# A change to a kernel

A Trainium2 kernel in raw Bass. Each change is traced through the code before it is run; then its result is given, and at the end why.

## The reference

~~~python
import numpy as np
import jax
import jax.numpy as jnp
def _softmax(x, axis=-1):
    return jax.nn.softmax(x, axis=axis)
def _gelu(x):
    return jax.nn.gelu(x, approximate=True)
def _silu(x):
    return jax.nn.silu(x)
def _sigmoid(x):
    return jax.nn.sigmoid(x)
def _layernorm(x, axis=-1, eps=1e-05):
    m = jnp.mean(x, axis=axis, keepdims=True)
    v = jnp.var(x, axis=axis, keepdims=True)
    return (x - m) / jnp.sqrt(v + eps)
def _scatter_add(tgt, idx, src, axis=0):
    return tgt.at[idx].add(src)
def _segment_sum(src, seg, n):
    return jax.ops.segment_sum(src, seg, n)
kernel_name = 'mk_adj_preln_d1_adj_r2_eeea70'
def setup_inputs(seed: int=0):
    np.random.seed(seed)
    _w = jnp.asarray
    def _rec_inputs():
        import jax
        import jax.numpy as jnp
        _gk = jax.random.key(seed)
        x = -0.0005207 + 1.001 * jax.random.normal(jax.random.fold_in(_gk, 1), (4096, 128), jnp.float32)
        _a = jax.random.bernoulli(jax.random.fold_in(_gk, 2), 0.00195312, (4096, 4096))
        adj = _a.astype(jnp.int32)
        return (x, adj)
    x, adj = _rec_inputs()
    def _L0_gnn_setup():
        import jax, jax.numpy as jnp
        import numpy as np
        ALPHA = 0.2
        MASK_VAL = -9000000000000000.0
        key = jax.random.key(seed)
        k1, k2, k3, k4 = jax.random.split(key, 4)
        N, Fin, Fout = (4096, 128, 128)
        h = jax.random.normal(k1, (N, Fin), dtype=jnp.float32)
        adj = jax.random.randint(k2, (N, N), 0, 2, dtype=jnp.int32)
        W = jax.random.normal(k3, (Fin, Fout), dtype=jnp.float32) * 0.06
        a = jax.random.normal(k4, (2 * Fout, 1), dtype=jnp.float32) * 0.06
        return {'h': h, 'adj': adj, 'W': W, 'a': a}
    _L0_gnn_all = _L0_gnn_setup()
    _L0_gnn_in = {k: v for k, v in _L0_gnn_all.items() if k in ('W', 'a')}
    del _L0_gnn_all
    return {'x': x, 'adj': adj, 'L0_gnn_W': _L0_gnn_in['W'], 'L0_gnn_a': _L0_gnn_in['a']}
def reference(x, adj, L0_gnn_W, L0_gnn_a):
    import jax
    import jax.numpy as jnp
    def _L0_gnn_ref(h, adj, W, a):
        import jax, jax.numpy as jnp
        import numpy as np
        ALPHA = 0.2
        MASK_VAL = -9000000000000000.0
        Fout = W.shape[1]
        Wh = h @ W
        a1, a2 = (a[:Fout, 0], a[Fout:, 0])
        e = (Wh @ a1)[:, None] + (Wh @ a2)[None, :]
        e = jnp.where(e > 0, e, ALPHA * e)
        e = jnp.where(adj > 0, e, MASK_VAL)
        attention = jax.nn.softmax(e, axis=1)
        h_prime = attention @ Wh
        return jax.nn.elu(h_prime)
    h = jnp.maximum(_layernorm(x, axis=-1), 0.0)
    x = x + _L0_gnn_ref(h, adj, L0_gnn_W, L0_gnn_a)
    return x
_drawn_inputs = setup_inputs
def setup_inputs(seed=0):
    import zlib
    import numpy as np
    out = dict(_drawn_inputs(seed))
    spreads = {}
    factors = {}
    for name, (base, spread) in spreads.items():
        noise = np.random.default_rng([zlib.crc32(name.encode()), seed]).standard_normal(out[name].shape)
        drawn = base * np.exp(spread * noise) if base else spread * noise
        out[name] = jnp.asarray(drawn.astype(out[name].dtype))
    for name, factor in factors.items():
        out[name] = (out[name] * factor).astype(out[name].dtype)
    return out
~~~

## The kernel

This version passes the check below. Parts that the changes do not touch are left out, as marked.

~~~python
from contextlib import ExitStack
import math
import concourse.bass as bass
from concourse import mybir
ALU = mybir.AluOpType
ACT = mybir.ActivationFunctionType
AX = mybir.AxisListType
F32 = mybir.dt.float32
F16 = mybir.dt.float16
BF16 = mybir.dt.bfloat16
I32 = mybir.dt.int32
U32 = mybir.dt.uint32
U8 = mybir.dt.uint8
P = 128
BT = 4
BLOCK = BT * P
CT = 2 * BT
CHUNK = CT * P
EPS = 1e-5
ALPHA = 0.2
B = 1.0 - ALPHA
LOG_WEIGHT = 7.5 * math.log(2.0)
LOG_VALUE = 10.0 * math.log(2.0)
SEED = 2.0 ** -50
WEIGHT_RANGE = (0.6, 60000.0)
VALUE_SQUARES = 60000.0 ** 2
VALUE_RMS = 4.0
MASKED = 9e15
RING = 4
WORDS = 4
PT = 3
def bass_graph_attention(nc: bass.Bass, x: bass.AP, adj: bass.AP, w: bass.AP, a: bass.AP, out: bass.AP):
    N, F = x.shape
    T = N // P
    NB = N // BLOCK
    G = NB // 2
    C = N // CHUNK
    U = NB
    V = F + 1
    W2 = F + 2
    VP = 160
    LO, HI = 0, 1
    BANKS = ((0, 3), (3, 6), (6, 8))
    assert F == P and w.shape == (F, F) and N == 4096
    x_v = x.rearrange("(b p q) f -> b p q f", p=P, q=BT)
    out_v = out.rearrange("(c b p q) f -> c p b q f", b=2, p=P, q=BT)
    adj_v = adj.rearrange("(c b p q) (u j) -> c b u p q j", b=2, p=P, q=BT, j=BLOCK)
    adj_rows_v = adj.rearrange("(b p q) j -> b p q j", p=P, q=BT)
    out_rows_v = out.rearrange("(b p q) f -> b p q f", p=P, q=BT)
    with ExitStack() as ctx:
        def sb(name, shape, dt):
            return ctx.enter_context(nc.sbuf_tensor(name, shape, dt))
        def ps(name, shape, dt):
            return ctx.enter_context(nc.psum_tensor(name, shape, dt))
        def sem(name):
            return ctx.enter_context(nc.semaphore(name))
        x_sb = sb("x_sb", [P, T, F], F32)
        raw = sb("raw", [P, RING, CT, BLOCK], I32)
        mask = sb("mask", [P, RING, CT, BLOCK], U8)
        words = sb("words", [P, WORDS, CHUNK], F32)
        g_row = sb("g_row", [P, N], F32)
        val = sb("val", [P, T, 2, VP], F16)
        wh_sb = sb("wh_sb", [P, T, W2], F32)
        h_t = sb("h_t", [P, 4, BLOCK], F32)
        hn = sb("hn", [P, 2, BT, F], F32)
        v32 = sb("v32", [P, 2, CT, F], F32)
        num = sb("num", [P, CT, V], F32)
        hp = sb("hp", [P, CT, F], F32)
# ... lines 69 to 74 left out
        ident_b = sb("ident_b", [P, P], BF16)
# ... lines 76 to 88 left out
        gq_word = sb("gq_word", [P, 2, T], F32)
# ... lines 90 to 98 left out
        general = sb("general", [1, 1], I32)
        slot = [raw[:, s].rearrange("p t j -> p (t j)") for s in range(RING)]
        adj_rows = slot[1]
        score = slot[2].bitcast(F32)
        keep = slot[3].bitcast(F32)
        weights_t = keep.rearrange("p (t i) -> p t i", i=P)
        f2_row = g_row[:]
        row_max = sb("row_max", [P, 2], F32)
        row_sum = sb("row_sum", [P, 2], F32)
        x_tile, res_tile, hp_tile, pos_tile, neg_tile = hn[:, 0, 0], hn[:, 0, 1], hn[:, 0, 2], hn[:, 0, 3], hn[:, 1, 0]
        acc = ps("acc", [P, 4, 512], F32)
        mask_t = ps("mask_t", [P, 2, 2, 512], F32)
        aux = acc[:, 3, :]
        words_h = words[:].bitcast(F16).rearrange("p s (i e) -> p s i e", e=2)
        gq_word_h = gq_word[:].bitcast(F16).rearrange("p u (t e) -> p u t e", e=2)
        mask_pairs = mask[:].bitcast(BF16).rearrange("p s t (j h) -> p s t j h", h=2)
        maskt_pairs = mask_t[:].bitcast(BF16)
        maskt_bytes = mask_t[:].bitcast(U8).rearrange("p s h (i e) -> p s h i e", e=2)
        def acc_tile(t):
            return acc[:, t // PT, (t % PT) * V:(t % PT + 1) * V]
        def acc_bank(k):
            t0, t1 = BANKS[k]
            return acc[:, k, 0:(t1 - t0) * V].rearrange("p (t v) -> p t v", v=V)
        def projected(bank, n):
            return bank[:, 0:n * W2].rearrange("p (t f) -> p t f", f=W2)
        def group(g):
            return slice(g * CT, (g + 1) * CT)
        def turned_bank(b):
            return mask_t[:, 1, b % 2, :]
        x_in = [sem(f"x_in{b}") for b in range(NB)]
        w_in = sem("w_in")
        raw_in = [[sem(f"raw_in{s}_{k}") for k in range(2)] for s in range(RING)]
        first_bytes = sem("first_bytes")
        act_bytes = sem("act_bytes")
        turned = sem("turned")
        words_ready = sem("words_ready")
        words_free = sem("words_free")
        acc_done = sem("acc_done")
        acc_free = sem("acc_free")
        ident_ready = sem("ident_ready")
        consts = sem("consts")
        warm_ready = sem("warm_ready")
        dve_chain = sem("dve_chain")
        mean_in = sem("mean_in")
        var_ready = sem("var_ready")
# ... lines 144 to 180 left out
        out_done = sem("out_done")
# ... lines 182 to 192 left out
        gen_exp = sem("gen_exp")
        gen_turned = sem("gen_turned")
        gen_copied = sem("gen_copied")
        gen_prod = sem("gen_prod")
        gen_neg = sem("gen_neg")
        gen_elu = sem("gen_elu")
        gen_res = sem("gen_res")
        gen_out = sem("gen_out")
        GEN_STEPS = 10
        OUT_DMAS = C - 1 + 4
        block = ctx.enter_context(nc.Block())
        def wait_bank(engine, c, k):
            if k < 2:
                engine.wait_ge(acc_done, 2 * c + k + 1)
            else:
                engine.wait_ge(words_free, U * BT * (c + 1))
        @block.sync
        def _(sp):
            def load_x(b):
                sp.dma_start(x_sb[:, b * BT:(b + 1) * BT, :], x_v[b]).then_inc(x_in[b], 16)
            def load_raw(n, k):
                sp.dma_start(raw[:, n % RING, k * BT:(k + 1) * BT], adj_v[n // U, k, n % U]).then_inc(raw_in[n % RING][k], 16)
            for b in range(4):
                load_x(b)
            load_raw(0, 0)
            for b in range(4, 6):
                load_x(b)
            load_raw(0, 1)
            for b in range(6, NB):
                load_x(b)
            for n in range(1, C * U):
                for k in range(2):
                    if n == RING and k == 0:
                        sp.wait_ge(first_bytes, 1)
                    elif n >= RING:
                        sp.wait_ge(act_bytes, 2 * (n - RING) + k)
                    load_raw(n, k)
            last = x_sb[:, (C - 1) * CT:C * CT]
            sp.wait_ge(last_res, 1)
            sp.dma_start(out_v[C - 1, :, 0, 0:3], last[:, 0:3]).then_inc(out_done, 16)
            sp.wait_ge(last_res, 2)
            sp.dma_start(out_v[C - 1, :, 0, 3:4], last[:, 3:4]).then_inc(out_done, 16)
            sp.dma_start(out_v[C - 1, :, 1, 0:2], last[:, 4:6]).then_inc(out_done, 16)
            sp.wait_ge(last_res, 3)
            sp.dma_start(out_v[C - 1, :, 1, 2:4], last[:, 6:8]).then_inc(out_done, 16)
            sp.wait_ge(general_ready, 1)
            with sp.If(sp.value_load(general[0:1, 0:1], min_val=0, max_val=1) > 0):
                sp.wait_ge(out_done, 16 * OUT_DMAS)
                with sp.Fori(0, NB) as b:
                    with sp.Fori(0, BT) as q:
                        sp.wait_ge(gen_res, b * BT + q + 1)
                        sp.nop(nofuse=True)
                        sp.dma_start(adj_rows, adj_rows_v[bass.ds(b, 1), :, bass.ds(q, 1)].rearrange("g p q j -> (g p q) j")
                                     ).then_inc(gen_in, 16)
                        sp.dma_start(x_tile, x_v[bass.ds(b, 1), :, bass.ds(q, 1)].rearrange("g p q f -> (g p q) f")
                                     ).then_inc(gen_in, 16)
                        sp.wait_ge(gen_res, b * BT + q + 2)
                        sp.nop(nofuse=True)
                        sp.dma_start(out_rows_v[bass.ds(b, 1), :, bass.ds(q, 1)].rearrange("g p q f -> (g p q) f"), res_tile
                                     ).then_inc(gen_out, 16)
                        sp.wait_ge(gen_out, (b * BT + q + 1) * 16)
                        sp.nop(nofuse=True)
            sp.wait_ge(out_done, 16 * OUT_DMAS)
        @block.gpsimd
        def _(pool):
            nc.gpsimd.memset(ident[:], 0.0).then_inc(ident_ready, 1)
            pool.wait_ge(ident_ready, 1)
            nc.gpsimd.affine_select(out=ident[:], in_=ident[:], compare_op=ALU.not_equal, fill=1.0, base=0,
                                    pattern=[[-1, P]], channel_multiplier=1).then_inc(ident_ready, 1)
            pool.wait_ge(ident_ready, 2)
            nc.gpsimd.tensor_copy(ident_b[:], ident[:]).then_inc(ident_ready, 1)
            nc.gpsimd.memset(ones[:], 1.0)
            nc.gpsimd.memset(seed_row[:], SEED).then_inc(consts, 1)
            pool.sem_inc(hp_ready, 1)
            def inverse_deviation(i, t0, t1):
                pool.wait_ge(var_ready, i + 1)
                nc.gpsimd.tensor_tensor(half_rstd[:, t0:t1], var4[:, t0:t1], minus_half[:, 0:t1 - t0], ALU.pow).then_inc(rstd_ready, 1)
            def centre(b):
                pool.wait_ge(mean_in, b // 2 + 2)
                pool.wait_ge(ht_ps, b - 1)
                for q in range(2, BT):
                    t = b * BT + q
                    last = nc.gpsimd.tensor_scalar(hn[:, b % 2, q], x_sb[:, t], -2.0, twice[:, t:t + 1], ALU.mult, ALU.add)
                last.then_inc(hn_pool, 1)
            def weigh(g):
                pool.wait_ge(z_ready, 2)
                if g == 2:
                    pool.wait_ge(vl_first, 2)
                if g == 3:
                    pool.wait_ge(vl_ready, 1)
                nc.gpsimd.tensor_tensor(v32[:, g % 2], wh_sb[:, group(g), 0:F],
                                        dv[:, group(g)].unsqueeze(2).broadcast_to([P, CT, F]), ALU.mult).then_inc(v32_ready, 1)
                pool.wait_ge(vh_ready, g + 2)
                nc.gpsimd.tensor_tensor(val[:, group(g), 1, 0:F], v32[:, g % 2], val[:, group(g), 0, 0:F], ALU.subtract
                                        ).then_inc(vl_ready, 1)
# ... lines 288 to 296 left out
            total = v32[:, 0]
            nc.gpsimd.tensor_tensor(total, wh_sb[:, group(0), 0:F], wh_sb[:, group(1), 0:F], ALU.add).then_inc(wh_sum, 1)
            for g in range(2, G):
                pool.wait_ge(wh_sum, g - 1)
                nc.gpsimd.tensor_tensor(total, total, wh_sb[:, group(g), 0:F], ALU.add).then_inc(wh_sum, 1)
            for i, n in enumerate((4, 2, 1)):
                pool.wait_ge(wh_sum, G - 1 + i)
                nc.gpsimd.tensor_tensor(total[:, 0:n], total[:, 0:n], total[:, n:2 * n], ALU.add).then_inc(wh_sum, 1)
            def tail(c):
                pool.wait_ge(rz_ready, c + 1)
                nc.gpsimd.tensor_tensor(hp[:], num[:, :, 0:F], rz[:].unsqueeze(2).broadcast_to([P, CT, F]), ALU.mult
                                        ).then_inc(hp_ready, 1)
                pool.wait_ge(hp_ready, c + 2)
                pool.nop(nofuse=True)
                nc.gpsimd.tensor_scalar(neg[:], hp[:], 0.0, None, ALU.min).then_inc(neg_ready, 1)
                pool.wait_ge(pos_ready, c + 1)
                nc.gpsimd.tensor_tensor(hp[:], hp[:], x_sb[:, group(c)], ALU.add).then_inc(sum_ready, 1)
                pool.wait_ge(res_ready, c + 1)
            pool.wait_ge(squares_ready, G)
            for c in range(C - 1):
                tail(c)
            nc.gpsimd.tensor_scalar(hp[:], x_sb[:, (C - 1) * CT:C * CT], -1.0, None, ALU.add).then_inc(less_one, 1)
            pool.drain().then_inc(pool_done, 1)
        @block.scalar
        def _(act):
# ... lines 322 to 325 left out
            def centre(b):
                act.wait_ge(mean_in, b + 1 if b < 2 else b // 2 + 2)
                if b >= 2:
                    act.wait_ge(ht_ps, b - 1)
                for q in range(2) if b >= 2 else range(2, BT):
                    t = b * BT + q
                    last = nc.scalar.activation(hn[:, b % 2, q], x_sb[:, t], ACT.Identity, scale=-2.0, bias=twice[:, t:t + 1])
                last.then_inc(hn_act, 1)
            def rectify(b):
                act.wait_ge(ht_ps, b + 1)
                if b >= 4:
                    act.wait_ge(wh_ps, 3 * (b // 2 - 2) + 3)
                nc.scalar.activation(h_t[:, b % 4], turned_bank(b), ACT.Relu, scale=-1.0).then_inc(ht_ready, 1)
            def exponentials(g0, g1):
                act.wait_ge(wh_ready, 3 * g1)
                tt = slice(g0 * CT, g1 * CT)
                f1, f2 = (wh_sb[:, tt, F + u] for u in range(2))
                for row, f, scale, bias in ((gq[:, 0, tt], f1, -B, log_weight), (gq[:, 1, tt], f2, B, log_weight),
                                            (dv[:, tt], f2, ALPHA, log_value)):
                    nc.scalar.activation(row, f, ACT.Exp, scale=scale, bias=bias[:, 0:1]).then_inc(exps_ready, 1)
            def high_values(g, t0, t1):
                if g == 0:
                    act.wait_ge(v32_first, t1 // BT)
                else:
                    act.wait_ge(v32_ready, g)
                nc.scalar.copy(val[:, g * CT + t0:g * CT + t1, 0, 0:F], v32[:, g % 2, t0:t1]).then_inc(vh_ready, 1)
            def to_bytes(c, u, k):
                n = c * U + u
                act.wait_ge(raw_in[u % RING][k], (2 * c + u // RING + 1) * 16)
                if n >= RING:
                    act.wait_ge(turned, n - RING + 1)
                nc.scalar.activation(mask[:, u % RING, k * BT:(k + 1) * BT], raw[:, u % RING, k * BT:(k + 1) * BT], ACT.Sigmoid,
                                     scale=64.0, bias=step_bias[:, 0:1]).then_inc(act_bytes, 1)
            def row_copy(g, k):
                act.wait_ge(spread_ps, 2 * g + k + 1)
                nc.scalar.copy(g_row[:, g * CHUNK + k * 512:g * CHUNK + (k + 1) * 512], mask_t[:, 0, k, :] if g == 0 else aux
                               ).then_inc(grow_ready, 1)
            def square(g):
                if g >= 1:
                    act.wait_ge(squares_ready, g)
                nc.scalar.activation(neg[:], val[:, group(g), 0, 0:F], ACT.Square, accum_out=squares[:, g:g + 1]
                                     ).then_inc(squares_ready, 1)
            centre(0)
# ... lines 369 to 408 left out
            act.wait_ge(vh_ready, 2 + G - 1)
            for g in range(G):
                square(g)
            def tail(c):
                act.wait_ge(neg_ready, c + 1)
                nc.scalar.activation(hp[:], hp[:], ACT.Relu).then_inc(pos_ready, 1)
                nc.scalar.activation(neg[:], neg[:], ACT.Exp).then_inc(ex_ready, 1)
            def store(c):
                act.wait_ge(res_ready, c + 1)
                act.dma_start(out_v[c].rearrange("p b q f -> p b (q f)"),
                              x_sb[:, group(c)].rearrange("p (b q) f -> p b (q f)", b=2)).then_inc(out_done, 16)
            for c in range(1, C):
                for u in range(6):
                    for k in range(2):
                        to_bytes(c, u, k)
                tail(c - 1)
                for u in range(6, U):
                    for k in range(2):
                        to_bytes(c, u, k)
                store(c - 1)
            nc.scalar.activation(warm[:], warm[:], ACT.Exp).then_inc(warm_ready, 1)
            act.drain().then_inc(act_done, 1)
            for k, (t0, t1) in enumerate(BANKS):
                act.wait_ge(last_rz, k + 1)
                if k < len(BANKS) - 1:
                    for t in range(t0, t1):
                        last = nc.scalar.activation(pos[:, t], num[:, t, 0:F], ACT.Relu, scale=rz[:, t:t + 1])
                    last.then_inc(last_pos, 1)
                for t in range(t0, t1):
                    last = nc.scalar.activation(neg[:, t], num[:, t, 0:F], ACT.Exp, scale=rz[:, t:t + 1])
                last.then_inc(last_ex, 1)
            act.wait_ge(general_ready, 1)
            with act.If(act.value_load(general[0:1, 0:1], min_val=0, max_val=1) > 0):
                act.sem_inc(gen_row, 1)
                with act.Fori(0, T) as t:
                    act.wait_ge(gen_spread, t + 1)
                    nc.scalar.copy(f2_row[:, bass.ds(t * P, P)], acc[:, 1, 0:P]).then_inc(gen_row, 1)
                with act.Fori(0, T) as t:
                    act.wait_ge(gen_max, t + 1)
                    nc.scalar.activation(score, score, ACT.Exp, bias=row_max[:, 1:2], accum_out=row_sum[:, 0:1]
# ... lines 449 to 452 left out
        def _(dve):
            links = [0]
            def link(ins):
                links[0] += 1
                ins.then_inc(dve_chain, 1)
                dve.wait_ge(dve_chain, links[0])
# ... lines 459 to 463 left out
            def row_halves(b):
                dve.wait_ge(x_in[b], 16)
                for t in range(b * BT, (b + 1) * BT):
                    last = nc.vector.bn_stats(stats[:, t, :], x_sb[:, t, :])
                return last
            def moments(i, t0, t1):
                tt = slice(t0, t1)
                nc.vector.tensor_tensor(twice[:, tt], stats[:, tt, 1], stats[:, tt, 4], ALU.add).then_inc(mean_in, 1)
                link(nc.vector.tensor_tensor(apart[:, tt], stats[:, tt, 1], stats[:, tt, 4], ALU.subtract))
                nc.vector.scalar_tensor_tensor(spread_sq[:, tt], stats[:, tt, 2], F * EPS, stats[:, tt, 5], ALU.add, ALU.add)
                link(nc.vector.tensor_tensor(apart[:, tt], apart[:, tt], apart[:, tt], ALU.mult))
                nc.vector.scalar_tensor_tensor(var4[:, tt], spread_sq[:, tt], 4.0 / F, apart[:, tt], ALU.mult, ALU.add
                                               ).then_inc(var_ready, 1)
            def centre(b):
                dve.wait_ge(mean_in, b + 1)
                for q in range(2):
                    t = b * BT + q
                    last = nc.vector.tensor_scalar(hn[:, b % 2, q], x_sb[:, t], -2.0, twice[:, t:t + 1], ALU.mult, ALU.add)
                last.then_inc(hn_dve, 1)
            def keep_projected(g, k):
                t0, t1 = BANKS[k]
                tt = slice(g * CT + t0, g * CT + t1)
                dve.wait_ge(wh_ps, 3 * g + k + 1)
                dve.wait_ge(rstd_ready, g + 2 if g else 1 + (t1 > BT))
                nc.vector.tensor_tensor(wh_sb[:, tt], projected(acc[:, k, :], t1 - t0),
                                        half_rstd[:, tt].unsqueeze(2).broadcast_to([P, t1 - t0, W2]), ALU.mult).then_inc(wh_ready, 1)
            def make_words(g0, g1, exps):
                tt = slice(g0 * CT, g1 * CT)
                dve.wait_ge(exps_ready, exps - 1)
                link(nc.vector.tensor_scalar(gq_hi[:, :, tt].bitcast(U32), gq[:, :, tt].bitcast(U32), 0xFFFFE000, None,
                                             ALU.bitwise_and))
                nc.vector.tensor_copy(gq_word_h[:, :, tt, HI], gq_hi[:, :, tt]).then_inc(word_ready, 1)
                nc.vector.tensor_tensor(gq_word_h[:, :, tt, LO], gq[:, :, tt], gq_hi[:, :, tt], ALU.subtract).then_inc(word_ready, 1)
            def split_weights_sums(g0, g1, exps):
                tt = slice(g0 * CT, g1 * CT)
                dve.wait_ge(exps_ready, exps)
                link(nc.vector.tensor_copy(val[:, tt, 0, F], dv[:, tt]))
                nc.vector.tensor_tensor(val[:, tt, 1, F], dv[:, tt], val[:, tt, 0, F], ALU.subtract).then_inc(z_ready, 1)
            def first_values(k):
                tt = slice(k * BT, (k + 1) * BT)
                dve.wait_ge(exps_ready, 3)
                nc.vector.tensor_tensor(v32[:, 0, tt], wh_sb[:, tt, 0:F], dv[:, tt].unsqueeze(2).broadcast_to([P, BT, F]), ALU.mult
                                        ).then_inc(v32_first, 1)
            def first_low_values(k):
                tt = slice(k * BT, (k + 1) * BT)
                dve.wait_ge(vh_ready, k + 1)
                nc.vector.tensor_tensor(val[:, tt, 1, 0:F], v32[:, 0, tt], val[:, tt, 0, 0:F], ALU.subtract).then_inc(vl_first, 1)
            def weights(c, u, q):
                n = c * U + u
                if q % 2 == 0:
                    if q == 0:
                        dve.wait_ge(turned, n + 1)
                if n >= 1:
                    dve.wait_ge(words_free, 4 * n + q - WORDS + 1)
                t = u * BT + q
                nc.vector.scalar_tensor_tensor(words[:, q], g_row[:, c * CHUNK:(c + 1) * CHUNK], gq_word[:, 1, t:t + 1],
                                               maskt_bytes[:, u % 2, q // 2, :, q % 2], ALU.max, ALU.mult).then_inc(words_ready, 1)
            def take_sums(c):
                dve.wait_ge(hp_ready, c + 1)
                for k, (t0, t1) in enumerate(BANKS):
                    wait_bank(dve, c, k)
                    nc.vector.tensor_tensor(num[:, t0:t1], acc_bank(k), seed_row[:].unsqueeze(1).broadcast_to([P, t1 - t0, V]), ALU.add
                                            ).then_inc(acc_free, 1)
                dve.wait_ge(acc_free, 3 * c + 3)
                nc.vector.reciprocal(rz[:], num[:, :, F]).then_inc(rz_ready, 1)
            def result(c):
                dve.wait_ge(ex_ready, c + 1)
                dve.wait_ge(sum_ready, c + 1)
                nc.vector.scalar_tensor_tensor(x_sb[:, group(c)], neg[:], -1.0, hp[:], ALU.add, ALU.add
                                               ).then_inc(res_ready, 1)
            for b in range(2):
                link(row_halves(b))
                moments(b, b * BT, (b + 1) * BT)
                centre(b)
            row_halves(2)
            link(row_halves(3))
            moments(2, CT, 2 * CT)
            for k in range(3):
                keep_projected(0, k)
            dve.wait_ge(raw_in[0][0], 16)
            nc.vector.tensor_scalar(mask[:, 0, 0:BT], raw[:, 0, 0:BT], 0, None, ALU.is_gt).then_inc(first_bytes, 1)
            make_words(0, 1, 3)
            first_values(0)
            split_weights_sums(0, 1, 3)
            row_halves(4)
            link(row_halves(5))
            moments(3, 2 * CT, 3 * CT)
            first_low_values(0)
            first_values(1)
# ... lines 553 to 567 left out
            for u in range(1, U):
                for q in range(BT):
# ... lines 570 to 573 left out
                    if (u, q) == (7, 2):
                        dve.wait_ge(mean_ps, 1)
                        dve.wait_ge(consts, 6)
                        nc.vector.tensor_scalar(seed_row[:, 0:F], aux[:, 0:F], SEED / N, None, ALU.mult).then_inc(mean_ready, 1)
                    weights(0, u, q)
            dve.wait_ge(mean_ready, 1)
# ... lines 580 to 589 left out
            W = 2 * T
# ... lines 591 to 597 left out
            def last_result(k):
                t0, t1 = BANKS[k]
                dve.wait_ge(last_ex, k + 1)
                nc.vector.scalar_tensor_tensor(x_sb[:, last + t0:last + t1], neg[:, t0:t1], 1.0, hp[:, t0:t1], ALU.min, ALU.add
                                               ).then_inc(last_res, 1)
# ... lines 603 to 618 left out
            dve.wait_ge(check_ps, 1)
            nc.vector.tensor_scalar(outside[:, 0:1], aux[0:1, 0:1], P * (W + G) - 0.5, None, ALU.is_lt)
            link(nc.vector.tensor_scalar(outside[:, 1:2], aux[0:1, 1:2], N * F * VALUE_RMS ** 2, None, ALU.is_lt))
            link(nc.vector.tensor_tensor(general[:], outside[:, 0:1], outside[:, 1:2], ALU.max))
            dve.wait_ge(act_done, 1)
            dve.wait_ge(pool_done, 1)
            dve.drain().then_inc(general_ready, 1)
            with dve.If(dve.value_load(general[0:1, 0:1], min_val=0, max_val=1) > 0):
                dve.sem_inc(gen_copied, 1)
                dve.sem_inc(gen_res, 1)
                dve.wait_ge(gen_row, T + 1)
                with dve.Fori(0, T) as t:
                    step = [0]
                    def then(ins):
                        step[0] += 1
                        ins.then_inc(gen_step, 1)
                        dve.wait_ge(gen_step, t * GEN_STEPS + step[0])
                    dve.wait_ge(gen_in, (t + 1) * 32)
                    nc.vector.tensor_scalar(keep.rearrange("p (b q j) -> p b q j", b=NB, q=BT),
                                            adj_rows.rearrange("p (b j q) -> p b q j", b=NB, q=BT), 0, None, ALU.is_gt)
                    then(nc.vector.tensor_scalar(score, f2_row, wh_sb[:, bass.ds(t, 1), F:F + 1].rearrange("p t f -> p (t f)"), None,
                                                 ALU.add))
                    then(nc.vector.scalar_tensor_tensor(score, score, ALPHA, score, ALU.mult, ALU.max))
                    then(nc.vector.tensor_tensor(score, score, keep, ALU.mult))
                    then(nc.vector.tensor_scalar(keep, keep, MASKED, -MASKED, ALU.mult, ALU.add))
                    then(nc.vector.tensor_tensor(score, score, keep, ALU.add))
                    then(nc.vector.tensor_reduce(row_max[:, 0:1], score, AX.X, ALU.max))
                    nc.vector.tensor_scalar(row_max[:, 1:2], row_max[:, 0:1], -1.0, None, ALU.mult).then_inc(gen_max, 1)
                    for half in range(2):
                        dve.wait_ge(gen_turned, 2 * t + half + 1)
                        nc.vector.tensor_copy(keep[:, half * N // 2:(half + 1) * N // 2].rearrange("p (b j) -> p b j", j=512),
                                              acc[:]).then_inc(gen_copied, 1)
                    dve.wait_ge(gen_exp, t + 1)
                    then(nc.vector.reciprocal(row_sum[:, 1:2], row_sum[:, 0:1]))
                    dve.wait_ge(gen_prod, t + 1)
                    then(nc.vector.tensor_scalar(hp_tile, mask_t[:, 1, 1, 0:F], row_sum[:, 1:2], None, ALU.mult))
                    nc.vector.tensor_scalar(neg_tile, hp_tile, 0.0, None, ALU.min).then_inc(gen_neg, 1)
                    then(nc.vector.tensor_scalar(pos_tile, hp_tile, 0.0, None, ALU.max))
                    then(nc.vector.tensor_tensor(pos_tile, pos_tile, x_tile, ALU.add))
                    dve.wait_ge(gen_elu, t + 1)
                    assert step[0] == GEN_STEPS
                    nc.vector.scalar_tensor_tensor(res_tile, neg_tile, -1.0, pos_tile, ALU.add, ALU.add).then_inc(gen_res, 1)
        @block.tensor
        def _(pe):
            pe.wait_ge(ident_ready, 3)
            pe.wait_ge(consts, 6)
            def turn_x(b):
                pe.wait_ge(hn_act, b + 1)
                if b < 2:
                    pe.wait_ge(hn_dve, b + 1)
                else:
                    pe.wait_ge(hn_pool, b - 1)
                    pe.wait_ge(ht_ready, b - 1)
                for q in range(BT):
                    last = nc.tensor.transpose(turned_bank(b)[:, q * P:(q + 1) * P], hn[:, b % 2, q], ident[:])
                last.then_inc(ht_ps, 1)
            def project(g, k):
                t0, t1 = BANKS[k]
                pe.wait_ge(ht_ready, 2 * g + 1 + (t1 > BT))
                if g >= 1:
                    pe.wait_ge(wh_ready, 3 * (g - 1) + k + 1)
                bank = projected(acc[:, k, :], PT)
                for t in range(t0, t1):
                    last = nc.tensor.matmul(bank[:, t - t0], h_t[:, (2 * g + t // BT) % 4, (t % BT) * P:(t % BT + 1) * P], w_sb[:],
                                            start=True, stop=True)
                last.then_inc(wh_ps, 1)
            def spread_words(g, k):
                pe.wait_ge(word_ready, 4 if g else 2)
                bank = mask_t[:, 0, k, :] if g == 0 else aux
                for q in range(BT):
                    t = g * CT + k * BT + q
                    last = nc.tensor.transpose(bank[:, q * P:(q + 1) * P], gq_word[:, 0, t:t + 1].broadcast_to([P, P]), ident[:])
                last.then_inc(spread_ps, 1)
            def turn(c, u):
                n = c * U + u
                pe.wait_ge(act_bytes, 2 * n + 1)
                if n >= 2:
                    pe.wait_ge(words_ready, 4 * (n - 1))
                for h in range(2):
                    for t in range(CT):
                        last = nc.tensor.transpose(maskt_pairs[:, u % 2, h, t * P:(t + 1) * P], mask_pairs[:, u % RING, t, :, h], ident_b[:])
                last.then_inc(turned, 1)
            def product(c, u, q):
                n = c * U + u
                first = (u, q) == (0, 0)
                pe.wait_ge(words_ready, 4 * n + q + 1)
                tile = u * BT + q
                for t in range(CT):
                    if first and t % PT == 0:
                        if c == 0:
                            pe.wait_ge(wh_ready, 3 * (G - 1) + t // PT + 1)
                        else:
                            pe.wait_ge(acc_free, 3 * (c - 1) + t // PT + 1)
                    high = words_h[:, q, t * P:(t + 1) * P, HI]
                    low = words_h[:, q, t * P:(t + 1) * P, LO]
                    nc.tensor.matmul(acc_tile(t), high, val[:, tile, 0, 0:V], start=first and t % PT == 0, stop=False, skip_group_check=True)
                    nc.tensor.matmul(acc_tile(t), high, val[:, tile, 1, 0:V], start=False, stop=False, skip_group_check=True)
                    last = nc.tensor.matmul(acc_tile(t), low, val[:, tile, 0, 0:V], start=False, stop=False, skip_group_check=True)
                    if (u, q) == (U - 1, BT - 1) and t in (2, 5):
                        last.then_inc(acc_done, 1)
                last.then_inc(words_free, 1)
            def last_product():
                pe.wait_ge(words_ready, N // P * C)
                for t in range(CT):
                    for q in range(BT):
                        tile = (U - 1) * BT + q
                        high = words_h[:, q, t * P:(t + 1) * P, HI]
                        low = words_h[:, q, t * P:(t + 1) * P, LO]
                        nc.tensor.matmul(acc_tile(t), high, val[:, tile, 0, 0:V], start=False, stop=False, skip_group_check=True)
                        nc.tensor.matmul(acc_tile(t), high, val[:, tile, 1, 0:V], start=False, stop=False, skip_group_check=True)
                        last = nc.tensor.matmul(acc_tile(t), low, val[:, tile, 0, 0:V], start=False, stop=False, skip_group_check=True)
                    if t in (2, 5, 7):
                        last.then_inc(acc_done, 1)
            def keep_awake(n):
                for _ in range(n):
                    nc.tensor.matmul(mask_t[:, 0, 0, :], ident_b[:], ident_b[:].unsqueeze(1).broadcast_to([P, BT, P]), start=True, stop=True)
# ... lines 735 to 737 left out
            nc.tensor.transpose(aux[:, 0:F], w_sb[:, 0:F], ident[:])
            nc.tensor.transpose(aux[:, F:W2], a_sb[:], ident[0:2, 0:2]).then_inc(wt_ps, 1)
            keep_awake(2)
            pe.wait_ge(wt_ready, 1)
            nc.tensor.matmul(aux[:, F:W2], wa_t[:, 0:F], wa_t[:, F:W2], start=True, stop=True).then_inc(wa_ps, 1)
            turn_x(1)
            pe.wait_ge(wa_ready, 1)
# ... lines 745 to 765 left out
            for u in range(U):
# ... lines 767 to 774 left out
                for q in range(BT):
                    product(0, u, q)
                    if q == 1:
                        if u == 0:
                            pe.wait_ge(ht_ready, NB)
                        turn(0, u + 1)
                    if u in (2, 3, 4) and q % 2 == 0:
                        i = 2 * (u - 2) + q // 2
                        if i >= 1:
                            pe.wait_ge(grow_ready, 2 + i)
                        spread_words(1 + i // 2, i % 2)
                    if (u, q) == (6, 3):
                        pe.wait_ge(grow_ready, 2 * G)
                        pe.wait_ge(wh_sum, G + 2)
                        nc.tensor.matmul(aux[:, 0:F], ones[:].broadcast_to([P, P]), v32[:, 0, 0], start=True, stop=True
                                         ).then_inc(mean_ps, 1)
            for c in range(1, C):
                for u in range(U):
                    if (c, u) == (C - 1, U - 1):
                        last_product()
                    else:
                        turn(c, u + 1)
                        for q in range(BT):
                            product(c, u, q)
            pe.wait_ge(check_ready, 1)
            pe.wait_ge(mean_ready, 1)
            nc.tensor.matmul(aux[0:1, 0:2], ones[:], check[:], start=True, stop=True).then_inc(check_ps, 1)
            pe.wait_ge(general_ready, 1)
            with pe.If(pe.value_load(general[0:1, 0:1], min_val=0, max_val=1) > 0):
                for t in range(T):
                    pe.wait_ge(gen_row, t + 1)
                    nc.tensor.transpose(acc[:, 1, 0:P], wh_sb[:, t, F + 1:W2].broadcast_to([P, P]), ident[:]).then_inc(gen_spread, 1)
                pe.wait_ge(gen_row, T + 1)
                with pe.Fori(0, T) as t:
                    pe.wait_ge(gen_exp, t + 1)
                    for half in range(2):
                        pe.wait_ge(gen_copied, 2 * t + half + 1)
                        for i in range(T // 2):
                            j = half * T // 2 + i
                            last = nc.tensor.transpose(acc[:, i // 4, (i % 4) * P:(i % 4 + 1) * P], score[:, j * P:(j + 1) * P], ident[:])
                        last.then_inc(gen_turned, 1)
                    pe.wait_ge(gen_copied, 2 * t + 3)
                    pe.wait_ge(gen_res, t + 1)
                    for j in range(T):
                        last = nc.tensor.matmul(mask_t[:, 1, 1, 0:F], weights_t[:, j], wh_sb[:, j, 0:F], start=(j == 0), stop=(j == T - 1))
                    last.then_inc(gen_prod, 1)
_INS = ['x', 'adj', 'L0_gnn_W', 'L0_gnn_a']
_OUTS = [((4096, 128), 'float32')]
def kernel(**inputs):
# ... lines 824 to 829 left out
    for name in _INS:
        a = _np.ascontiguousarray(inputs[name])
        arrays[f"in_{name}_dram"] = a
        args.append(nc.dram_tensor(f"in_{name}_dram", a.shape, _mybir.dt.from_np(a.dtype), kind="ExternalInput").ap())
    for i, (shape, dtype) in enumerate(_OUTS):
        dt = _mybir.dt.from_np(_np.dtype(dtype))
        args.append(nc.dram_tensor(f"out_{i}_dram", shape, dt, kind="ExternalOutput").ap())
# ... lines 837 to 841 left out
~~~

## The check

Each version is built for the chip and then run in the instruction-level simulator with its race detector on. The run must end, and the outputs must be finite and agree with the reference within bounds. A version can fail by a data race, a semaphore race, a deadlock, NaN or inf, wrong values, a read of memory that it has not written, or a refusal by the build. The simulator fills memory that was never written with NaN and refuses most reads of bytes that still belong to an earlier tile.

## Change 1, to the kernel above

~~~diff
--- before.py
+++ after.py
@@ -36,17 +36,19 @@
     G = NB // 2
     C = N // CHUNK
     U = NB
+    BESIDE = (C - 1) * U
     V = F + 1
     W2 = F + 2
     VP = 160
     LO, HI = 0, 1
     BANKS = ((0, 3), (3, 6), (6, 8))
     assert F == P and w.shape == (F, F) and N == 4096
-    x_v = x.rearrange("(b p q) f -> b p q f", p=P, q=BT)
-    out_v = out.rearrange("(c b p q) f -> c p b q f", b=2, p=P, q=BT)
-    adj_v = adj.rearrange("(c b p q) (u j) -> c b u p q j", b=2, p=P, q=BT, j=BLOCK)
-    adj_rows_v = adj.rearrange("(b p q) j -> b p q j", p=P, q=BT)
-    out_rows_v = out.rearrange("(b p q) f -> b p q f", p=P, q=BT)
+    x_v = x.rearrange("(b g p e) f -> b p g (e f)", g=2, p=P, e=2)
+    out_v = out.rearrange("(c d p e) f -> c p d (e f)", d=4, p=P, e=2)
+    adj_v = adj.rearrange("(c d p e) (u j) -> c d u p e j", d=4, p=P, e=2, j=BLOCK)
+    x_rows_v = x.rearrange("(d p e) f -> d p e f", p=P, e=2)
+    adj_rows_v = adj.rearrange("(d p e) j -> d p e j", p=P, e=2)
+    out_rows_v = out.rearrange("(d p e) f -> d p e f", p=P, e=2)
     with ExitStack() as ctx:
         def sb(name, shape, dt):
             return ctx.enter_context(nc.sbuf_tensor(name, shape, dt))
@@ -111,9 +113,12 @@
         aux = acc[:, 3, :]
         words_h = words[:].bitcast(F16).rearrange("p s (i e) -> p s i e", e=2)
         gq_word_h = gq_word[:].bitcast(F16).rearrange("p u (t e) -> p u t e", e=2)
-        mask_pairs = mask[:].bitcast(BF16).rearrange("p s t (j h) -> p s t j h", h=2)
+        mask_pairs = mask[:].bitcast(BF16).rearrange("p s t (h j) -> p s t h j", h=2)
         maskt_pairs = mask_t[:].bitcast(BF16)
         maskt_bytes = mask_t[:].bitcast(U8).rearrange("p s h (i e) -> p s h i e", e=2)
+        beside_bufs = [h_t[:, 0:2], h_t[:, 2:4], v32[:, 0], v32[:, 1]] + [raw[:, s, 0:2] for s in range(RING)]
+        beside_pairs = [s.rearrange("p a b -> p (a b)").bitcast(BF16).rearrange("p (m i) -> p m i", i=P) for s in beside_bufs]
+        beside_bytes = [s.rearrange("p a b -> p (a b)").bitcast(U8).rearrange("p (t h i e) -> p t h i e", h=2, i=P, e=2) for s in beside_bufs]
         def acc_tile(t):
             return acc[:, t // PT, (t % PT) * V:(t % PT + 1) * V]
         def acc_bank(k):
@@ -131,6 +136,7 @@
         first_bytes = sem("first_bytes")
         act_bytes = sem("act_bytes")
         turned = sem("turned")
+        beside = [sem(f"beside{u}") for u in range(U)]
         words_ready = sem("words_ready")
         words_free = sem("words_free")
         acc_done = sem("acc_done")
@@ -199,7 +205,7 @@
         gen_res = sem("gen_res")
         gen_out = sem("gen_out")
         GEN_STEPS = 10
-        OUT_DMAS = C - 1 + 4
+        OUT_DMAS = C - 1 + 3
         block = ctx.enter_context(nc.Block())
         def wait_bank(engine, c, k):
             if k < 2:
@@ -209,9 +215,10 @@
         @block.sync
         def _(sp):
             def load_x(b):
-                sp.dma_start(x_sb[:, b * BT:(b + 1) * BT, :], x_v[b]).then_inc(x_in[b], 16)
+                sp.dma_start(x_sb[:, b * BT:(b + 1) * BT, :].rearrange("p (g e) f -> p g (e f)", e=2), x_v[b]).then_inc(x_in[b], 16)
             def load_raw(n, k):
-                sp.dma_start(raw[:, n % RING, k * BT:(k + 1) * BT], adj_v[n // U, k, n % U]).then_inc(raw_in[n % RING][k], 16)
+                for d in (2 * k, 2 * k + 1):
+                    sp.dma_start(raw[:, n % RING, 2 * d:2 * d + 2], adj_v[n // U, d, n % U]).then_inc(raw_in[n % RING][k], 16)
             for b in range(4):
                 load_x(b)
             load_raw(0, 0)
@@ -227,30 +234,31 @@
                     elif n >= RING:
                         sp.wait_ge(act_bytes, 2 * (n - RING) + k)
                     load_raw(n, k)
-            last = x_sb[:, (C - 1) * CT:C * CT]
+            def store_last(d0, d1):
+                sp.dma_start(out_v[C - 1, :, d0:d1], x_sb[:, (C - 1) * CT + 2 * d0:(C - 1) * CT + 2 * d1].rearrange("p (d e) f -> p d (e f)", e=2)
+                             ).then_inc(out_done, 16)
             sp.wait_ge(last_res, 1)
-            sp.dma_start(out_v[C - 1, :, 0, 0:3], last[:, 0:3]).then_inc(out_done, 16)
+            store_last(0, 1)
             sp.wait_ge(last_res, 2)
-            sp.dma_start(out_v[C - 1, :, 0, 3:4], last[:, 3:4]).then_inc(out_done, 16)
-            sp.dma_start(out_v[C - 1, :, 1, 0:2], last[:, 4:6]).then_inc(out_done, 16)
+            store_last(1, 3)
             sp.wait_ge(last_res, 3)
-            sp.dma_start(out_v[C - 1, :, 1, 2:4], last[:, 6:8]).then_inc(out_done, 16)
+            store_last(3, 4)
             sp.wait_ge(general_ready, 1)
             with sp.If(sp.value_load(general[0:1, 0:1], min_val=0, max_val=1) > 0):
                 sp.wait_ge(out_done, 16 * OUT_DMAS)
-                with sp.Fori(0, NB) as b:
-                    with sp.Fori(0, BT) as q:
-                        sp.wait_ge(gen_res, b * BT + q + 1)
+                with sp.Fori(0, T // 2) as d:
+                    with sp.Fori(0, 2) as e:
+                        sp.wait_ge(gen_res, d * 2 + e + 1)
                         sp.nop(nofuse=True)
-                        sp.dma_start(adj_rows, adj_rows_v[bass.ds(b, 1), :, bass.ds(q, 1)].rearrange("g p q j -> (g p q) j")
+                        sp.dma_start(adj_rows, adj_rows_v[bass.ds(d, 1), :, bass.ds(e, 1)].rearrange("g p e j -> (g p e) j")
                                      ).then_inc(gen_in, 16)
-                        sp.dma_start(x_tile, x_v[bass.ds(b, 1), :, bass.ds(q, 1)].rearrange("g p q f -> (g p q) f")
+                        sp.dma_start(x_tile, x_rows_v[bass.ds(d, 1), :, bass.ds(e, 1)].rearrange("g p e f -> (g p e) f")
                                      ).then_inc(gen_in, 16)
-                        sp.wait_ge(gen_res, b * BT + q + 2)
+                        sp.wait_ge(gen_res, d * 2 + e + 2)
                         sp.nop(nofuse=True)
-                        sp.dma_start(out_rows_v[bass.ds(b, 1), :, bass.ds(q, 1)].rearrange("g p q f -> (g p q) f"), res_tile
+                        sp.dma_start(out_rows_v[bass.ds(d, 1), :, bass.ds(e, 1)].rearrange("g p e f -> (g p e) f"), res_tile
                                      ).then_inc(gen_out, 16)
-                        sp.wait_ge(gen_out, (b * BT + q + 1) * 16)
+                        sp.wait_ge(gen_out, (d * 2 + e + 1) * 16)
                         sp.nop(nofuse=True)
             sp.wait_ge(out_done, 16 * OUT_DMAS)
         @block.gpsimd
@@ -351,11 +359,18 @@
                 nc.scalar.copy(val[:, g * CT + t0:g * CT + t1, 0, 0:F], v32[:, g % 2, t0:t1]).then_inc(vh_ready, 1)
             def to_bytes(c, u, k):
                 n = c * U + u
-                act.wait_ge(raw_in[u % RING][k], (2 * c + u // RING + 1) * 16)
+                act.wait_ge(raw_in[u % RING][k], (2 * c + u // RING + 1) * 32)
                 if n >= RING:
                     act.wait_ge(turned, n - RING + 1)
+                if n >= BESIDE + RING:
+                    act.wait_ge(beside[u - RING], 16)
                 nc.scalar.activation(mask[:, u % RING, k * BT:(k + 1) * BT], raw[:, u % RING, k * BT:(k + 1) * BT], ACT.Sigmoid,
                                      scale=64.0, bias=step_bias[:, 0:1]).then_inc(act_bytes, 1)
+            def turn_beside(u):
+                act.wait_ge(act_bytes, 2 * (BESIDE + u) + 1)
+                act.wait_ge(words_ready, BT * (BESIDE - U))
+                act.dma_start(beside_pairs[u], mask_pairs[:, u % RING].rearrange("p t h j -> p (t h j)"), transpose=True
+                              ).then_inc(beside[u], 16)
             def row_copy(g, k):
                 act.wait_ge(spread_ps, 2 * g + k + 1)
                 nc.scalar.copy(g_row[:, g * CHUNK + k * 512:g * CHUNK + (k + 1) * 512], mask_t[:, 0, k, :] if g == 0 else aux
@@ -415,16 +430,19 @@
                 nc.scalar.activation(neg[:], neg[:], ACT.Exp).then_inc(ex_ready, 1)
             def store(c):
                 act.wait_ge(res_ready, c + 1)
-                act.dma_start(out_v[c].rearrange("p b q f -> p b (q f)"),
-                              x_sb[:, group(c)].rearrange("p (b q) f -> p b (q f)", b=2)).then_inc(out_done, 16)
+                act.dma_start(out_v[c], x_sb[:, group(c)].rearrange("p (d e) f -> p d (e f)", e=2)).then_inc(out_done, 16)
             for c in range(1, C):
                 for u in range(6):
                     for k in range(2):
                         to_bytes(c, u, k)
+                    if c == C - 1:
+                        turn_beside(u)
                 tail(c - 1)
                 for u in range(6, U):
                     for k in range(2):
                         to_bytes(c, u, k)
+                    if c == C - 1:
+                        turn_beside(u)
                 store(c - 1)
             nc.scalar.activation(warm[:], warm[:], ACT.Exp).then_inc(warm_ready, 1)
             act.drain().then_inc(act_done, 1)
@@ -511,13 +529,20 @@
             def weights(c, u, q):
                 n = c * U + u
                 if q % 2 == 0:
-                    if q == 0:
+                    if q == 0 and n < BESIDE:
                         dve.wait_ge(turned, n + 1)
                 if n >= 1:
                     dve.wait_ge(words_free, 4 * n + q - WORDS + 1)
                 t = u * BT + q
-                nc.vector.scalar_tensor_tensor(words[:, q], g_row[:, c * CHUNK:(c + 1) * CHUNK], gq_word[:, 1, t:t + 1],
-                                               maskt_bytes[:, u % 2, q // 2, :, q % 2], ALU.max, ALU.mult).then_inc(words_ready, 1)
+                word, row = words[:, q], g_row[:, c * CHUNK:(c + 1) * CHUNK]
+                if n < BESIDE:
+                    turned_bytes = maskt_bytes[:, u % 2, q // 2, :, q % 2]
+                else:
+                    if q == 0:
+                        dve.wait_ge(beside[u], 16)
+                    turned_bytes = beside_bytes[u][:, :, q // 2, :, q % 2]
+                    word, row = (v.rearrange("p (t i) -> p t i", i=P) for v in (word, row))
+                nc.vector.scalar_tensor_tensor(word, row, gq_word[:, 1, t:t + 1], turned_bytes, ALU.max, ALU.mult).then_inc(words_ready, 1)
             def take_sums(c):
                 dve.wait_ge(hp_ready, c + 1)
                 for k, (t0, t1) in enumerate(BANKS):
@@ -540,7 +565,7 @@
             moments(2, CT, 2 * CT)
             for k in range(3):
                 keep_projected(0, k)
-            dve.wait_ge(raw_in[0][0], 16)
+            dve.wait_ge(raw_in[0][0], 32)
             nc.vector.tensor_scalar(mask[:, 0, 0:BT], raw[:, 0, 0:BT], 0, None, ALU.is_gt).then_inc(first_bytes, 1)
             make_words(0, 1, 3)
             first_values(0)
@@ -634,8 +659,8 @@
                         ins.then_inc(gen_step, 1)
                         dve.wait_ge(gen_step, t * GEN_STEPS + step[0])
                     dve.wait_ge(gen_in, (t + 1) * 32)
-                    nc.vector.tensor_scalar(keep.rearrange("p (b q j) -> p b q j", b=NB, q=BT),
-                                            adj_rows.rearrange("p (b j q) -> p b q j", b=NB, q=BT), 0, None, ALU.is_gt)
+                    nc.vector.tensor_scalar(keep.rearrange("p (d e j) -> p d e j", j=P, e=2),
+                                            adj_rows.rearrange("p (d j e) -> p d e j", j=P, e=2), 0, None, ALU.is_gt)
                     then(nc.vector.tensor_scalar(score, f2_row, wh_sb[:, bass.ds(t, 1), F:F + 1].rearrange("p t f -> p (t f)"), None,
                                                  ALU.add))
                     then(nc.vector.scalar_tensor_tensor(score, score, ALPHA, score, ALU.mult, ALU.max))
@@ -696,7 +721,7 @@
                     pe.wait_ge(words_ready, 4 * (n - 1))
                 for h in range(2):
                     for t in range(CT):
-                        last = nc.tensor.transpose(maskt_pairs[:, u % 2, h, t * P:(t + 1) * P], mask_pairs[:, u % RING, t, :, h], ident_b[:])
+                        last = nc.tensor.transpose(maskt_pairs[:, u % 2, h, t * P:(t + 1) * P], mask_pairs[:, u % RING, t, h], ident_b[:])
                 last.then_inc(turned, 1)
             def product(c, u, q):
                 n = c * U + u
@@ -793,7 +818,8 @@
                     if (c, u) == (C - 1, U - 1):
                         last_product()
                     else:
-                        turn(c, u + 1)
+                        if c * U + u + 1 < BESIDE:
+                            turn(c, u + 1)
                         for q in range(BT):
                             product(c, u, q)
             pe.wait_ge(check_ready, 1)
~~~

### Trace

1. Hunks in order.
 - Constants and views: `BESIDE = (C - 1) * U`; `x_v`, `out_v`, `adj_v`, `adj_rows_v`, `out_rows_v` regrouped to 256-row groups with e=2; new `x_rows_v`.
 - Aliases: `mask_pairs` becomes `(h j)`; `beside_bufs`, `beside_pairs`, `beside_bytes` over `h_t`, `v32` and `raw[:, s, 0:2]`.
 - Semaphores `beside[0..7]`; `OUT_DMAS` is C-1+3.
 - SP: `load_x` view; `load_raw` issues two DMAs; three last stores; general loop by d, e.
 - ACT: `to_bytes` waits multiples of 32 and, for n >= BESIDE+RING, `beside[u - RING]`; new `turn_beside`; `store` view; calls in the c == C-1 loop.
 - DVE: `weights` takes `turned` only for n < BESIDE, otherwise `beside[u]`; first-bytes wait 32; general `keep` view.
 - PE: the source slice of `turn`, and `turn` only when the next n < BESIDE.

2. Numbering. Row tile t = 2d+e holds node 256d + 2p + e. `x_v` puts b, g, e at node 512b+256g+2p+e, in tile 4b+2g+e, so the two agree. Column side: pair index h*128+j covers bytes 256h+2j+e, node 512u+256h+2j+e, tile 4u+2h+e. `weights` picks h = q//2 and e = q%2, with tile u*BT+q. Rows of chunk c: `raw[:, slot, 2d:2d+2]` receives `adj_v[c, d, u]`, so t = 2d+e again. The same numbering holds for `out_v`, and the general `keep` view orders (d e j) from (d j e). No value error here.

3. Raw semaphores. Is the doubled count consistent? Each `load_raw(n, k)` adds 32 to `raw_in[n % 4][k]`. Use number 2c+u//4+1 of the slot gives (2c+u//RING+1)*32. For n=0 that is 32, as in `dve.wait_ge(raw_in[0][0], 32)`; for n=28 (c=3, u=4) it is 8*32=256, the eighth load. Two DMAs share one semaphore, but the wait is for the full sum of both, and the next pair for that slot and k is issued only after `act_bytes` 2(n-4)+k (or `first_bytes`), which follows the consumption. The Trainium skill's page "DMA: Bandwidth & Descriptors" warns of intermediate counts; the full 32 covers both transfers.

4. Stores. `last_res` 1, 2, 3 cover tiles 0-2, 3-5, 6-7. `store_last(0, 1)` takes tiles 0-1 after 1; `store_last(1, 3)` tiles 2-5 after 2; `store_last(3, 4)` tiles 6-7 after 3. Three DMAs plus three from `store(c)` give 6 = `OUT_DMAS` with C=4. The totals agree.

5. New buffers. `h_t[:, 0:2]` is 2*512*4 = 4096 bytes per partition, `v32[:, 0]` is 8*128*4 = 4096, and `raw[:, s, 0:2]` is 4096. As BF16 each has 2048 elements, m=16 by i=128. The source `mask_pairs[:, u % RING]` flattened is 8*2*128 = 2048. Block m = 2t+h matches `(t h i e)`, so `beside_bytes` yields [P, 8, 128], the shape of `word` and `row`. The transpose is issued from ACT, with a 2-byte dtype, 128 partitions and an SBUF destination, as the same skill page requires. All eight transposes are on the ACT stream, so no second stream exists to corrupt them. How the builder orders a 2-D source into a 3-D destination is not stated by the skill; the block order is the natural one.

6. Are the buffers free? `act.wait_ge(words_ready, BT * (BESIDE - U))` is 64. The 64th word of n=15 needed `words_free` 60, hence PE products long after the projections that read `h_t` and after the mean matmul reading `v32[:, 0]` at (6, 3) of c=0. For u=4..7 the buffer is `raw` slot u-4, whose last data is n=24+u; `act_bytes` 2(24+u)+1 says both halves were converted, and SP issues no load beyond n=31. The buffers are free on the printed lines; v32[:, 1] depends on a `vl_ready` wait of PE in left-out lines.

7. `turned`, producer side. The only printed increment is `last.then_inc(turned, 1)` in `turn`. In c=0 the loop calls `turn(0, u + 1)` for n=1..8, with n=0 in left-out lines. For c=1 it is n=9..16. For c=2, u=0..6 gives n=17..23; at u=7 the test is 2*8+7+1 = 24 < 24, false. For c=3 every value exceeds 24. The final count of `turned` is 24. The old total of 32 matched DVE's last wait n+1 = 32, so no hidden line supplies surplus.

8. `turned`, waiting side. DVE: n < 24, so its largest wait is `turned` 24, met. ACT in `to_bytes`: the context lines `if n >= RING:` / `act.wait_ge(turned, n - RING + 1)` remain, without an upper limit on n, and the added `if n >= BESIDE + RING:` stands beside them and does not replace them. For n=24..27 the wait is 21..24, met by PE's turns of n=20..23. For n=28 (c=3, u=4, k=0) it is 28-4+1 = 25. Is there any increment number 25? Step 7 ends at 24. None arrives.

9. Following the stop. ACT has issued `turn_beside(0..3)` and blocks on `turned` 25. It never issues `turn_beside(4)`, so `beside[4]` stays 0. DVE makes words for n=24..27 and stops at `dve.wait_ge(beside[4], 16)` for n=28, q=0. PE stops in `product(3, 4, 0)` at `words_ready` 4*28+1 = 113, with 112 given. SP waits in `load_raw` no further than its data permits: n=31 needs `act_bytes` 2*27+k, met; then it waits for `last_res` 1, which DVE never reaches. Pool waits in `tail(2)`: it posts `neg_ready`, then needs `pos_ready` 3, but ACT's `tail(2)` lies after u=5. All engines stand still, on every schedule.

10. Could a fault come earlier? PSUM use by `turn` ends with n=23 and no other writer enters that bank. Mask slot reuse for n=24..27 is protected by `turned` 21..24. DVE operands in the beside form are three-dimensional in SBUF with a [P, 1] scalar; U8 bytes at step 2 may start anywhere. The race candidate is the transposes of n=24..27 into `h_t` and `v32`, closed in step 6 apart from that unseen `vl_ready` wait. A refusal of the transpose's operand shapes is possible but nothing printed supports it.

11. Weighing. The layout, counts and buffers agree; the one certain fault is the retained `turned` wait at n=28, asking for 25 when 24 are ever given. The forecast is a deadlock in the last chunk, ahead of any wrong value; a build refusal of the transposing DMA is the lesser possibility.

Verdict before the run: it deadlocks (chance of passing: 3 in 100).

### Result

The version deadlocked.

~~~text
DeadlockException: Deadlock detected!
simulate(): machine quiescent with 46 timeline(s) still parked — deadlock:
  core 0 I-1257: parked on SemWait { wait: SyncWait { sync_type: semaphore, id: 124, ant_name: Some("beside4"), wait_mode: sem_ge_imm, wait_value: Some(16), wait_reg: None }, receive_overhead_ns: 7 }
  core 0 I-245: parked on SemWait { wait: SyncWait { sync_type: semaphore, id: 174, ant_name: Some("last_res"), wait_mode: sem_ge_imm, wait_value: Some(1), wait_reg: None }, receive_overhead_ns: 0 }
  core 0 I-410: parked on SemWait { wait: SyncWait { sync_type: semaphore, id: 166, ant_name: Some("pos_ready"), wait_mode: sem_ge_imm, wait_value: Some(3), wait_reg: None }, receive_overhead_ns: 35 }
  core 0 I-4872: parked on SemWait { wait: SyncWait { sync_type: semaphore, id: 128, ant_name: Some("words_ready"), wait_mode: sem_ge_imm, wait_value: Some(113), wait_reg: None }, receive_overhead_ns: 29 }
[cut]
~~~

## Trying a fix

Step 8 found it: `to_bytes` for n=28 asks for `turned` 25 of 24. Message ties: I-1257 is DVE at `beside4` 16, I-4872 PE at `words_ready` 113, I-410 Pool at `pos_ready` 3. From n=28 only `beside[u - RING]` may guard the mask slot.

~~~diff
--- before.py
+++ after.py
@@ -361,8 +361,8 @@
                 n = c * U + u
                 act.wait_ge(raw_in[u % RING][k], (2 * c + u // RING + 1) * 32)
-                if n >= RING:
-                    act.wait_ge(turned, n - RING + 1)
                 if n >= BESIDE + RING:
                     act.wait_ge(beside[u - RING], 16)
+                elif n >= RING:
+                    act.wait_ge(turned, n - RING + 1)
                 nc.scalar.activation(mask[:, u % RING, k * BT:(k + 1) * BT], raw[:, u % RING, k * BT:(k + 1) * BT], ACT.Sigmoid,
                                      scale=64.0, bias=step_bias[:, 0:1]).then_inc(act_bytes, 1)
~~~

ACT now asks `turned` for at most 24, which PE supplies, and n=28..31 wait for the transposes that read the same mask slots, `beside[0]` to `beside[3]`. No count or buffer changes. The remaining risk is what the stop hid: the block order inside the transposes, their writes into `raw[:, s, 0:2]`, and the last stores. The printed counts and views agree, so a pass is the likelier outcome. Chance of passing: 85 in 100.

The patched version passed the check.

The run confirms that the `turned` wait was the fault and that no second fault stops the check; the patched version was not run on a chip. The patch cures it and gives up no overlap or part of the change. "only `beside[u - RING]` may guard the mask slot" is too strong: `words_ready` at 4*(n - RING)+1 also follows that transpose. Nothing printed shows that the run entered the general path, so the pass does not prove its rewritten views.

## Why change 1 failed

The rule is that a wait must not exceed all the increments its semaphore gets; it comes from the code. Before the change PE turned every n up to 31, so `turned` at n - RING + 1 was reachable and protected each mask slot until its transposes had read it. The Trainium skill's page "Debugging Trainium Hangs" lists unsatisfiable semaphore waits as a cause of hangs, so a chip would hang too (not run).

The trace in hindsight. The forecast was right. Steps 7 and 8 decided it, and step 9 predicted the parked waits that the message prints. Step 7's inference from the old total is weak: a wait for at least 32 would not exclude a surplus. The two runs do, since the version stopped with this wait and passed without it.
Step 10 is false where it says "no other writer enters that bank": `turn` of n = 23 uses `mask_t[:, 1]`, and the general path's matmul writes `mask_t[:, 1, 1, 0:F]`; it runs after `general_ready`, so the verdict is untouched.
Step 5 guessed the block order of the transposing DMA, and step 6 left `v32[:, 1]` to unseen lines. The patched version passed the check with both unchanged, which settles those doubts for the simulator and not for the chip.

To carry over. When a change stops a producer's increments after some iteration, recount that semaphore's final total and compare it with the largest value that each remaining waiter asks for, including waits in functions where a new wait was added beside the old one.
